# A change to a kernel

A Trainium2 kernel in raw Bass. Each change is traced through the code before it is run; then its result is given, and at the end why.

## The inputs

The reference program's inputs, by name, type and shape:

~~~text
L0_attn_x: float32 [4, 2048, 512]
L0_attn_log_tau: float32 [64]
L0_attn_log_dt: float32 []
L0_attn_mix: float32 [512, 64]
L0_attn_D: float32 [512]
L0_attn_norm1_w: float32 [512]
L0_attn_norm1_b: float32 [512]
L0_attn_norm2_w: float32 [512]
L0_attn_norm2_b: float32 [512]
L0_attn_fc1_w: float32 [2048, 512]
L0_attn_fc1_b: float32 [2048]
L0_attn_fc2_w: float32 [512, 2048]
L0_attn_fc2_b: float32 [512]
L0_ffn_w_freq_real: float32 [512, 512]
L0_ffn_w_freq_imag: float32 [512, 512]
L0_ffn_bias: float32 [512]
~~~

## The kernel

This version passes the check below. Parts that the changes do not touch are left out, as marked.

~~~python
from contextlib import ExitStack
import numpy as np
import concourse.bass as bass
from concourse import mybir
ALU = mybir.AluOpType
ACT = mybir.ActivationFunctionType
F32 = mybir.dt.float32
F16 = mybir.dt.float16
I32 = mybir.dt.int32
BF16 = mybir.dt.bfloat16
AX_X = mybir.AxisListType.X
AX_XY = mybir.AxisListType.XY
RMAX = bass.bass_isa.ReduceOp.max
P = 128
BATCH, TIME, C, HID, NST = 4, 2048, 512, 2048, 64
KC = C // P
HC = HID // P
TILES = BATCH * TIME // P
PER_BATCH = TIME // P
GT = 4
# ... lines 21 to 28 left out
BLK = 128
BLOCKS = C // BLK
# ... lines 31 to 33 left out
REG = 8192
def broadcast_rows(ap, n, parts=P):
    return bass.AP(tensor=ap.tensor, offset=0, ap=[[0, parts], [1, n]])
def build(nc, x, wr, wi, ffn_bias, fc1t, fc2t, fc1b, fc2b, n1w, n1b, n2w, n2b, dskip, mixt, log_tau, log_dt,
# ... lines 38 to 44 left out
    with ExitStack() as ctx:
        def sb(name, shape, dt):
            return ctx.enter_context(nc.sbuf_tensor(name, shape, dt))
        def sem(name):
            return ctx.enter_context(nc.semaphore(name))
        arena = sb("arena", [P, 5 * REG], F32)
        def area(start, cols):
            return arena[:, start:start + cols]
        ident = sb("ident", [P, P], F32)
        m_parts = sb("m_parts", [P, 2, KC, C], F16)
        ring = sb("ring", [P, 4, C], F32)
        taps = sb("taps", [P, 4, P, 2, OC], F16)
        half_bias = sb("half_bias", [P, C], F32)
        w1s = sb("w1s", [P, C], F32)
        b1s = sb("b1s", [P, C], F32)
        to_state = sb("to_state", [P, 2, P], F16)
        from_state = sb("from_state", [P, 2, P], F16)
        carry = sb("carry", [P, C], F32)
        mix_s = sb("mix_s", [P, C], F32)
        state_parts = sb("state_parts", [P, 2, C], F16)
        alpha1 = sb("alpha1", [P, TILES], F32)
# ... lines 66 to 72 stand in the diff
        peak_k = sb("peak_k", [P, KC], F32)
        n2ws = sb("n2ws", [P, KC], F32)
        sc = sb("sc", [P, 20 + HC], F32)
        bounds = sb("bounds", [P, 8], F32)
        ubias = sb("ubias", [P, GT], F32)
        b1n = sb("b1n", [P, HC], F32)
        b1p = sb("b1p", [P, HC], F32)
        colsb = sb("colsb", [P, HC + 2 * KC], F32)
# ... lines 81 to 84 left out
        zt = taps_flat[:, one_block:2 * one_block].rearrange("p (r s k t) -> p r s k t", r=2, s=2, k=KC)
# ... lines 86 to 88 left out
        uring = taps_flat[:, 2 * one_block:4 * one_block].bitcast(F32).rearrange("p (r c) -> p r c", r=GT)
        u_all = area(REG, 4 * REG).bitcast(F16).rearrange("p (b s c t) -> p b s c t", b=BLOCKS, s=2, c=BLK)
# ... lines 91 to 133 left out
        fc2_bias = b1s[:, :]
        z3 = ring
        def bank(i):
            return psum[:, i, :]
        def scale(i):
# ... lines 139 to 148 left out
        fc1_stored, b1n_stored, b1n_loaded = sem("fc1_stored"), sem("b1n_stored"), sem("b1n_loaded")
# ... lines 150 to 157 left out
        x_loaded = [sem(f"x_loaded{i}") for i in range(4)]
        x1_stored = [sem(f"x1_stored{i}") for i in range(4)]
        x_bn, x_aggr, x_var, x_rstd, x_coef = [sem(n) for n in ("x_bn", "x_aggr", "x_var", "x_rstd", "x_coef")]
        z_ready, zt_psum, zt_high, zt_low = [sem(n) for n in ("z_ready", "zt_psum", "zt_high", "zt_low")]
        ffn_psum, x1_ready, bias_split = sem("ffn_psum"), sem("x1_ready"), sem("bias_split")
        x1_bn, x1_aggr, x1_var, x1_rstd = [sem(n) for n in ("x1_bn", "x1_aggr", "x1_var", "x1_rstd")]
# ... lines 164 to 169 stand in the diff
        first_loaded = [sem(f"first_loaded{j}") for j in range(GT)]
        state_psum, state_scanned, state_mixed = sem("state_psum"), sem("state_scanned"), sem("state_mixed")
        state_high, state_low, state_zero = sem("state_high"), sem("state_low"), sem("state_zero")
        y_psum, y_staged = sem("y_psum"), sem("y_staged")
        y_stored = [[sem(f"y_stored{b}_{i}") for i in range(8 if b == 0 else 1)] for b in range(BLOCKS)]
        w1_loaded, fc2b_loaded = sem("w1_loaded"), sem("fc2b_loaded")
# ... lines 176 to 197 left out
        def is_first(g):
            return isinstance(g, int) and g == 0
        def is_last(g):
            return isinstance(g, int) and g == GROUPS - 1
        def rows(dram, g):
            return dram[bass.ds(g * (GT * P), GT * P), :].rearrange("(j p) c -> p j c", j=GT)
        def each_tile(eng, slot):
            def step(g, quad, q):
                for j in range(GT):
                    slot(g, quad, q, j)
            step(-1, -1, 3)
            for g in range(4):
                step(g, 0, g)
            with eng.Fori(1, QUADS - 1) as quad:
                for i in range(4):
# ... lines 213 to 218 stand in the diff
                self.g = g + over
                turns, self.q = divmod(q + over, 4)
                self.quad = quad + turns
                self.n = 4 * self.g + self.j
                self.real = not isinstance(g, int) or 0 <= self.g < GROUPS
        def at_least(eng, semaphore, value):
            if not (isinstance(value, int) and value <= 0):
                eng.wait_ge(semaphore, value)
        N_SMALLS = 13
        BIAS_STEPS = 12
# ... lines 229 to 232 left out
        A_STEPS = ("exp ln e_taps e_out e_in e_tile at0 at1 at2 at3 high0 high1 m0 high2 m1 high3 m2 m3 "
                   "bias").split()
# ... lines 235 to 239 left out
        def _(sp):
# ... lines 241 to 250 left out
            sp.dma_start(w1s[:, :], broadcast_rows(n1w, C)).then_inc(smalls_loaded, 16)
            sp.dma_start(b1s[:, :], broadcast_rows(n1b, C)).then_inc(smalls_loaded, 16)
            for dst, src in ((wr_sb, wr), (cos_sb, cos_t), (wi_sb, wi), (sin_sb, sin_t)):
                sp.dma_start(dst, src.rearrange("(k p) n -> p k n", p=P)).then_inc(tables_loaded, 16)
# ... lines 255 to 264 left out
            sp.dma_start(w1_dram, wsplit).then_inc(fc1_stored, 16)
            sp.wait_ge(taps_stored, 32)
            sp.dma_start(taps_dram, bass.AP(tensor=taps_one.tensor, offset=0,
                                            ap=[[0, COPIES], [1, OBLOCKS * TAPROWS * 2 * OC]]))\
              .then_inc(taps_copied, 16)
            sp.wait_ge(prep_a, A["bias"])
            sp.dma_start(b1n_dram, b1n_row).then_inc(b1n_stored, 16)
            sp.wait_ge(b1n_stored, 16)
# ... lines 273 to 276 left out
            def load(g, quad, q):
                sp.wait_ge(u_norm, 4 * g)
                sp.sem_inc(sp_gate, 1)
                sp.wait_ge(x1_stored[(q - 1) % 4], 16 * ((quad if q else quad - 1) + 1))
# ... lines 281 to 293 left out
            def load_taps(o):
                copy, row, per = OBLOCKS * TAPROWS * 2 * OC, 2 * OC, P // 2 // COPIES
                for part, cols in ((0, P), (1, P // 2)):
                    dst = taps[part * (P // 2):(part + 1) * (P // 2), o % 4, P - cols:P, :, :]\
# ... lines 298 to 300 left out
                    sp.dma_start(dst, src).then_inc(taps_loaded[o % 4], 16)
            sp.wait_ge(taps_copied, 16)
            sp.wait_ge(ffn_psum, TILES)
            load_taps(0)
            load_taps(1)
            sp.wait_ge(u_high, TILES)
# ... lines 307 to 340 left out
            for b in range(1, BLOCKS - 1):
# ... lines 342 to 347 left out
            for i in range(8):
                store_y(BLOCKS - 1, i)
            def load_y(g):
                sp.dma_start(ybuf, y_dram[bass.ds(g * GT, GT), :, :].rearrange("j p c -> p j c"))\
# ... lines 352 to 354 left out
            sp.wait_ge(y_stored[BLOCKS - 1][0], 16 * 8)
            sp.wait_ge(y_direct, 1)
            def step(g, pair, par):
                if not is_last(g):
                    sp.wait_ge(gt_psum, 4 * g + 4)
                    load_y(g + 1)
                    if not is_first(g):
                        sp.wait_ge(x2_ready, 4 * g)
                    load_r(g + 1, 1 - par)
                if not is_first(g):
# ... lines 365 to 372 left out
        def _(pool):
# ... lines 374 to 387 left out
                               pattern=[[-1, P]], channel_multiplier=1).then_inc(pool_set, 1)
            pool.memset(carry[:, 0:C:PER_BATCH], 0.0).then_inc(pool_set, 1)
            def reduce_peaks(i):
                pool.wait_ge(prep_v, V[f"peaks{i}" if i != 2 else "m3"])
                a, b = ((0, 4), (4, 5), (5, 9), (9, 11))[i]
# ... lines 393 to 405 stand in the diff
            for i in range(3):
                pool.memset(bias_rows[32 * i:32 * i + 1, :], 1.0).then_inc(bias_split, 1)
            pool.wait_ge(bias_split, 4)
            pool.wait_ge(prep_v, V["scales2"])
            pool.tensor_scalar(bias_rest, half_bias[:, :], scale(C_B), None, ALU.mult).then_inc(bias_split, 1)
            count = 5
            for at, n in ((slice(0, P), 1), (slice(32, 64), 1), (slice(64, P), 2)):
                for _ in range(n):
                    if at.start:
                        pool.wait_ge(bias_split, count)
                        pool.tensor_tensor(bias_rest[at, :], bias_rest[at, :], bias_parts[at, :], ALU.subtract)\
                            .then_inc(bias_split, 1)
                        count += 1
                    pool.wait_ge(bias_split, count)
# ... lines 420 to 445 stand in the diff
            pool.wait_ge(u_high, TILES)
            pool.wait_ge(u_low, TILES)
            pool.memset(taps[P // 2:P, :, 0:P // 2, :, :].rearrange("p r t s c -> p r (t s c)"), 0.0)\
                .then_inc(taps_zeroed, 1)
            def mix(o, i):
                pool.wait_ge(state_scanned, o + 1)
                pool.tensor_tensor(ring[:, i, :].rearrange("p (c t) -> p c t", c=OC),
                                   ring[:, i, :].rearrange("p (c t) -> p c t", c=OC),
                                   mix_s[:, bass.ds(o * OC, OC)].unsqueeze(2).to_broadcast([P, OC, TILES]),
# ... lines 455 to 461 left out
            def residual(g, par):
                pool.wait_ge(xm_var, g + 1)
                power(va[:, 1, :], va[:, 0, :], xm_rstd)
                for j in range(GT):
                    pool.wait_ge(r_sum, 4 * g + j + 1)
                    pool.tensor_tensor(rbuf[par][:, j, :], rbuf[par][:, j, :], fc2_bias, ALU.add)\
# ... lines 468 to 470 left out
            def step(g, pair, par):
                if not is_first(g):
                    for j in range(GT):
                        pool.wait_ge(z3_ready, 4 * (g - 1) + j + 1)
                        pool.tensor_tensor(x2buf[1 - par][:, j, :], x2buf[1 - par][:, j, :], half_bias[:, :],
                                           ALU.add).then_inc(x2b_ready, 1)
                if not is_last(g):
# ... lines 478 to 480 left out
                power(va[:, 4, :], va[:, 3, :], x2_rstd)
            each_group(pool, step)
            for j in range(GT):
                pool.wait_ge(z3_ready, 4 * (GROUPS - 1) + j + 1)
                pool.tensor_tensor(x2buf[1][:, j, :], x2buf[1][:, j, :], half_bias[:, :], ALU.add)\
                    .then_inc(x2b_ready, 1)
        @block.scalar
        def _(act):
# ... lines 489 to 491 left out
            act.activation(tmp_b, tmp_b, ACT.Ln, bias=1.0).then_inc(prep_a, 1)
            act.wait_ge(prep_v, V["dt"])
            act.wait_ge(pool_set, 9)
            act.activation(e_taps, steps, ACT.Exp, scale=neg_a[:, 64:65]).then_inc(prep_a, 1)
            act.activation(e_out, steps, ACT.Exp, scale=neg_a[:, 64:65], bias=neg_a[:, 64:65]).then_inc(prep_a, 1)
            act.activation(e_in, neg_a[:, 0:64], ACT.Exp, scale=left).then_inc(prep_a, 1)
            act.activation(e_tile, neg_a[:, 64:65], ACT.Exp, scale=float(P)).then_inc(prep_a, 1)
            for oc in range(KC):
# ... lines 500 to 503 left out
                act.activation(first_sb[:, 2 * (oc % 2), :], bank(b)[:, 0:HALF], ACT.Copy)
                act.activation(first_sb[:, 2 * (oc % 2) + 1, :], bank(b + 2)[:, 0:HALF], ACT.Copy)\
                   .then_inc(prep_a, 1)
            def m_even(i):
# ... lines 508 to 510 left out
                act.activation(even_sb[:, i % 2, :], bank(M_BANKS[i])[:, 0:HALF], ACT.Copy).then_inc(prep_a, 1)
            def w1_high(k):
                act.activation(wsplit_k[:, 0, k, :], wfull1[:, k, :], ACT.Copy, scale=n2ws[:, k:k + 1])\
# ... lines 514 to 523 left out
            def slot(g, quad, q, j):
                t = Tile(g, quad, q, j, 1)
                if t.real:
                    act.wait_ge(zt_psum, t.n + 1)
                    at_least(act, ffn_psum, t.n - 1)
                    act.activation(zt[:, t.j % 2, 0, :, :].rearrange("p k t -> p (k t)"), bank(t.j % 2), ACT.Copy)\
                       .then_inc(zt_high, 1)
                t = Tile(g, quad, q, j, 2)
                if t.real:
# ... lines 533 to 554 stand in the diff
                       .then_inc(prep_a, 1)
            each_tile(act, slot)
            def state_part(o, i):
                act.wait_ge(state_mixed, o + 1)
                at_least(act, y_psum, o - 1)
                src = ring[:, i, :].rearrange("p (c t) -> p c t", t=PER_BATCH)[:, :, 0:PER_BATCH - 1]
                dst = state_parts[:, i % 2, :].rearrange("p (c t) -> p c t", t=PER_BATCH)[:, :, 1:PER_BATCH]
                act.activation(dst, src, ACT.Copy).then_inc(state_high, 1)
            def stage_y(blk, o, i):
                act.wait_ge(y_psum, o + 1)
                stage = area(blk * REG, REG).rearrange("p (t c) -> p c t", c=BLK)
                act.activation(stage[:, bass.ds((o - blk * (BLK // OC)) * OC, OC), :],
                               bank(4 + i).rearrange("p (c t) -> p c t", c=OC), ACT.Copy, scale=scale(C_Y))\
                   .then_inc(y_staged, 1)
            def w2_high_part(h):
                act.activation(w2_sb[:, 0, bass.ds(h, 1), :], w2_full[:, bass.ds(h, 1), :], ACT.Copy,
                               scale=scale(S_W2)).then_inc(w2_high, 1)
# ... lines 572 to 589 left out
            def z2(g, j):
                act.wait_ge(xm_coef, g + 1)
                act.wait_ge(r_sum, 4 * g + j + 1)
                act.activation(ybuf[:, j, :], ybuf[:, j, :], ACT.Identity,
                               scale=va[:, 1, j:j + 1], bias=va[:, 2, j:j + 1]).then_inc(z2_ready, 1)
            def g_high(g, j):
                act.wait_ge(gt_psum, 4 * g + j + 1)
                act.activation(gt[:, 0, :, j * P:(j + 1) * P], bank(2 + j % 2).rearrange("p (k t) -> p k t", k=KC),
                               ACT.Copy).then_inc(gt_high, 1)
            def z3_norm(g, par):
                act.wait_ge(x2_coef, g + 1)
                for j in range(GT):
                    act.activation(z3[:, j, :], x2buf[par][:, j, :], ACT.Identity,
                                   scale=va[:, 4, j:j + 1], bias=va[:, 5, j:j + 1]).then_inc(z3_ready, 1)
            def z3_high(g, j):
                act.wait_ge(z3t_psum, 4 * g + j + 1)
                act.activation(z3t[:, j, 0, :, :].rearrange("p k t -> p (k t)"), bank(2 + j % 2), ACT.Copy)\
# ... lines 607 to 633 left out
        def _(dve):
            count = [0]
            def done(ins, name):
# ... lines 637 to 661 left out
            for half in range(2):
                ins = dve.scalar_tensor_tensor(out=to_state[:, 1, half * NST:(half + 1) * NST], in0=e_in,
# ... lines 664 to 672 left out
            ins = peak_of(3, b1s[:, :])
            done(ins, "peaks0")
            dve.wait_ge(peaks_reduced, 1)
            dve.scalar_tensor_tensor(out=bounds[:, 0:1], in0=peak_all[:, 2:3], scalar=23.0, in1=peak_all[:, 3:4],
                                     op0=ALU.mult, op1=ALU.add)
            done(dve.scalar_tensor_tensor(out=bounds[:, 1:2], in0=peak_all[:, 0:1], scalar=1024.0,
                                          in1=peak_all[:, 1:2], op0=ALU.mult, op1=ALU.add), "bound0")
            def exponents(n, src, name):
                dve.tensor_scalar(bounds[:, 0:n], src, 2.0 ** -100, None, ALU.max).then_inc(bounds_ready, 1)
                dve.wait_ge(bounds_ready, name + 1)
                done(dve.tensor_scalar(bounds[:, 0:n].bitcast(I32), bounds[:, 0:n].bitcast(I32), 0x7F800000, None,
                                       ALU.bitwise_and), f"e{name}")
                own(f"e{name}")
                done(dve.reciprocal(bounds[:, 4:4 + n], bounds[:, 0:n]), f"r{name}")
# ... lines 687 to 689 left out
            dve.tensor_scalar(scale(S_U), bounds[:, 4:5], 2.0 ** 14, None, ALU.mult)
            dve.tensor_scalar(scale(S_K), bounds[:, 5:6], 2.0 ** 14, None, ALU.mult)
            dve.tensor_scalar(scale(C_MIX), bounds[:, 5:6], 2.0 ** -16, None, ALU.mult)
            done(dve.tensor_scalar(scale(C_Y), bounds[:, 0:1], bounds[:, 1:2], 2.0 ** -28, ALU.mult, ALU.mult),
# ... lines 694 to 696 left out
            dve.tensor_scalar(w1s[:, :], w1s[:, :], scale(S_U), None, ALU.mult)
            done(dve.tensor_scalar(b1s[:, :], b1s[:, :], scale(S_U), None, ALU.mult), "vecs")
            dve.wait_ge(prep_pe, E["taps"])
            k_psum = bank(7).rearrange("p (b c) -> p b c", c=OC)
            k_out = taps_out.rearrange("p (b s c) -> p b s c", s=2, c=OC)
            done(dve.tensor_scalar(k_out[:, :, 0, :], k_psum, scale(S_K), None, ALU.mult), "k_high")
            own("k_high")
            done(dve.scalar_tensor_tensor(out=k_out[:, :, 1, :], in0=k_psum, scalar=scale(S_K),
                                          in1=k_out[:, :, 0, :], op0=ALU.mult, op1=ALU.subtract), "k_low")
            done(dve.tensor_scalar(mix_s[:, :], mix_s[:, :], scale(C_MIX), None, ALU.mult), "mixw")
            def moments(tiles, chain, bn_done, aggr_done, var_done, var_out, g, waits, some=range(GT)):
# ... lines 708 to 715 left out
                for j in range(GT):
                    ins = dve.bn_aggr(mv[:, chain, j, :], bn[:, chain, j, :])
                ins.then_inc(aggr_done, 1)
                dve.wait_ge(aggr_done, g + 1)
                dve.tensor_scalar(var_out, mv[:, chain, :, 1], EPS, None, ALU.add).then_inc(var_done, 1)
            def x_moments(g, quad, q, some):
                if 0 in some:
                    dve.wait_ge(x_loaded[q], 16 * quad + 16)
# ... lines 724 to 733 stand in the diff
                for dst, first, psum_term, sign in ((at_re, first_sb[:, 2 * (oc % 2), :], bank(b + 1), 1),
                                                    (at_im, first_sb[:, 2 * (oc % 2) + 1, :], bank(b + 3), -1)):
                    rest = dst[:, oc, C - 1:HALF - 1:-1]
                    if sign > 0:
                        dve.tensor_tensor(dst[:, oc, 0:HALF], first, psum_term[:, 0:HALF], ALU.add)
                        dve.tensor_tensor(rest, first[:, 1:HALF - 1], psum_term[:, 1:HALF - 1], ALU.subtract)
                    else:
                        dve.tensor_tensor(dst[:, oc, 0:HALF], first, psum_term[:, 0:HALF], ALU.subtract)
                        ins = dve.scalar_tensor_tensor(out=rest, in0=psum_term[:, 1:HALF - 1], scalar=-1.0,
                                                       in1=first[:, 1:HALF - 1], op0=ALU.mult, op1=ALU.subtract)
                done(ins, f"at{oc}")
            def peak_chunk(k):
                dve.wait_ge(fc1_loaded, 16)
                done(dve.tensor_reduce(peak_k[:, k:k + 1], wfull1[:, k, :], AX_X, ALU.max,
# ... lines 748 to 756 left out
            done(dve.tensor_tensor(peak_k[:, :], peak_k[:, :], colsb[:, HC:HC + KC], ALU.mult), "pkw")
            own("pkw")
            done(peak_of(4, peak_k[:, :]), "peaks1")
# ... lines 760 to 762 left out
            dve.tensor_scalar(scale(C_W1), bounds[:, 0:1], 2.0 ** -14, None, ALU.mult)
            done(dve.tensor_scalar(n2ws[:, :], colsb[:, HC:HC + KC], bounds[:, 4:5], 2.0 ** 14, ALU.mult, ALU.mult),
                 "scales1")
            x_moments(0, 0, 0, range(GT))
            def m_whole(i):
                dve.wait_ge(prep_a, A[f"m{i}"])
                odd = bank(M_BANKS[i] + 1)
                dve.tensor_tensor(m_full[:, i, 0:HALF], even_sb[:, i % 2, :], odd[:, 0:HALF], ALU.add)
                dve.tensor_tensor(m_full[:, i, C - 1:HALF - 1:-1], even_sb[:, i % 2, 1:HALF - 1],
                                  odd[:, 1:HALF - 1], ALU.subtract).then_inc(m_written, 1)
                dve.wait_ge(m_written, i + 1)
                done(peak_of(5 + i, m_full[:, i, :]), f"m{i}")
            def w1_low(k):
                dve.wait_ge(prep_a, A[f"high{k}"])
                done(dve.scalar_tensor_tensor(out=wsplit_k[:, 1, k, :], in0=wfull1[:, k, :],
                                              scalar=n2ws[:, k:k + 1], in1=wsplit_k[:, 0, k, :],
# ... lines 779 to 785 stand in the diff
            w1_low(2)
            m_whole(3)
            dve.wait_ge(peaks_reduced, 3)
            done(dve.tensor_reduce(bounds[:, 2:3], peak_all[:, 5:9], AX_X, ALU.max), "bound2")
            own("bound2")
            exponents(1, bounds[:, 2:3], 2)
            dve.tensor_scalar(scale(S_M), bounds[:, 4:5], 2.0 ** 14, None, ALU.mult)
            dve.tensor_scalar(scale(C_B), bounds[:, 4:5], 2.0 ** 14 * 2 * C, None, ALU.mult)
            done(dve.tensor_scalar(scale(C_M), bounds[:, 0:1], 2.0 ** -14 * 0.5 / C, None, ALU.mult), "scales2")
# ... lines 795 to 797 left out
            done(dve.tensor_scalar(m_flat[:, 0, :], m_src, scale(S_M), None, ALU.mult), "mhigh")
            own("mhigh")
            done(dve.scalar_tensor_tensor(out=m_flat[:, 1, :], in0=m_src, scalar=scale(S_M), in1=m_flat[:, 0, :],
                                          op0=ALU.mult, op1=ALU.subtract), "mlow")
            w1_low(3)
            def v_variance(g):
                dve.wait_ge(x1_rstd, g + 1)
                dve.tensor_tensor(va[:, 5, :], mv[:, 1, :, 1], va[:, 4, :], ALU.mult).then_inc(v_var0, 1)
                dve.wait_ge(v_var0, 3 * g + 1)
                dve.tensor_tensor(va[:, 5, :], va[:, 5, :], va[:, 4, :], ALU.mult).then_inc(v_var0, 1)
                dve.wait_ge(v_var0, 3 * g + 2)
                dve.tensor_scalar(va[:, 5, :], va[:, 5, :], EPS, None, ALU.add).then_inc(v_var, 1)
                at = bass.ds(4 * g, GT)
                dve.tensor_copy(alpha1[:, at], va[:, 4, :])
                dve.scalar_tensor_tensor(out=beta1[:, at], in0=mv[:, 1, :, 0], scalar=-1.0, in1=va[:, 4, :],
# ... lines 813 to 829 stand in the diff
                    dve.tensor_tensor(zt[:, t.j % 2, 1, :, :].rearrange("p k t -> p (k t)"), bank(t.j % 2),
                                      zt[:, t.j % 2, 0, :, :].rearrange("p k t -> p (k t)"), ALU.subtract)\
                       .then_inc(zt_low, 1)
                t = Tile(g, quad, q, j, -1)
                if t.real:
                    def x1(i):
                        dve.wait_ge(ffn_psum, t.n + 1)
                        dve.scalar_tensor_tensor(out=xbuf[t.q][:, t.j, :], in0=bank(2 + t.j % 2), scalar=scale(C_M),
                                                 in1=xbuf[t.q][:, t.j, :], op0=ALU.mult, op1=ALU.add)\
                           .then_inc(x1_ready, 1)
                        dve.wait_ge(x1_ready, t.n + 1)
# ... lines 841 to 848 stand in the diff
                    at = bass.ds(t.n, 1)
                    dve.tensor_tensor(u_all[:, :, 1, :, at],
                                      uring[:, t.j, :].rearrange("p (b c o) -> p b c o", b=BLOCKS, o=1),
                                      u_all[:, :, 0, :, at], ALU.subtract).then_inc(u_low, 1)
            each_tile(dve, slot)
            firsts = state_parts[:, :, :].rearrange("p i (c t) -> p i c t", t=PER_BATCH)[:, :, :, 0:1]
            dve.memset(firsts, 0.0).then_inc(state_zero, 1)
            def scan(o, i):
                dve.wait_ge(state_psum, o + 1)
                at_least(dve, state_low, o - 3)
                dve.tensor_tensor_scan(ring[:, i, :], carry[:, :], bank(i), 0.0, ALU.mult, ALU.add)\
                   .then_inc(state_scanned, 1)
            def low_part(o, i):
                dve.wait_ge(state_high, o + 1)
                src = ring[:, i, :].rearrange("p (c t) -> p c t", t=PER_BATCH)[NST:P, :, 0:PER_BATCH - 1]
                dst = state_parts[:, i % 2, :].rearrange("p (c t) -> p c t", t=PER_BATCH)[NST:P, :, 1:PER_BATCH]
                dve.tensor_tensor(dst, src, dst, ALU.subtract).then_inc(state_low, 1)
            def w2_peak(h, i):
                dve.tensor_reduce(w2_peak_cols[:, bass.ds(h, 1)], w2_full[:, bass.ds(h, 1), :], AX_XY, ALU.max,
                                  apply_absolute_value=True).then_inc(w2_peaks, 1)
            def w2_scales():
                dve.wait_ge(w2_peaks, HC + 1)
                peak_of(9, w2_peak_cols)
                done(peak_of(10, b1p[:, :]), "peaks3")
                dve.wait_ge(peaks_reduced, 4)
                dve.tensor_copy(bounds[:, 2:3], peak_all[:, 9:10])
                done(dve.scalar_tensor_tensor(out=bounds[:, 3:4], in0=peak_all[:, 4:5], scalar=float(C),
                                              in1=peak_all[:, 10:11], op0=ALU.mult, op1=ALU.add), "bound3")
                own("bound3")
                exponents(2, bounds[:, 2:4], 3)
                dve.tensor_scalar(scale(S_W2), bounds[:, 4:5], 2.0 ** 14, None, ALU.mult)
                dve.tensor_scalar(scale(S_H), bounds[:, 5:6], 2.0 ** 14, None, ALU.mult)
                done(dve.tensor_scalar(scale(C_2), bounds[:, 0:1], bounds[:, 1:2], 2.0 ** -28, ALU.mult,
                                       ALU.mult), "scales3")
                own("scales3")
            def w2_low_part(h):
                dve.wait_ge(w2_high, h + 1)
                dve.scalar_tensor_tensor(out=w2_sb[:, 1, bass.ds(h, 1), :], in0=w2_full[:, bass.ds(h, 1), :],
                                         scalar=scale(S_W2), in1=w2_sb[:, 0, bass.ds(h, 1), :],
                                         op0=ALU.mult, op1=ALU.subtract).then_inc(w2_low, 1)
            def quad_of_eights(q, first=False):
                for i in range(4):
# ... lines 891 to 893 left out
                    if isinstance(q, int) and PEAKS <= q < PEAKS + 4:
# ... lines 895 to 902 left out
            dve.tensor_tensor(b1p[:, :], b1n[:, :], colsb[:, 0:HC], ALU.add).then_inc(w2_peaks, 1)
# ... lines 904 to 917 left out
            def mixed(g, j, pair, par):
# ... lines 919 to 923 left out
                dve.scalar_tensor_tensor(out=ybuf[:, j, :], in0=rbuf[par][:, j, :],
                                         scalar=alpha1[:, bass.ds(4 * g + j, 1)], in1=ybuf[:, j, :],
                                         op0=ALU.mult, op1=ALU.add).then_inc(xm_sum, 1)
                dve.wait_ge(xm_sum, 4 * g + j + 1)
                ins = dve.bn_stats(bn[:, 0, j, :], ybuf[:, j, :])
                if j == GT - 1:
# ... lines 930 to 936 left out
                    dve.tensor_scalar(va[:, 0, :], mv[:, 0, :, 1], EPS, None, ALU.add).then_inc(xm_var, 1)
# ... lines 938 to 943 left out
            def residual(g, j, par):
                dve.scalar_tensor_tensor(out=rbuf[par][:, j, :], in0=ybuf[:, j, :],
                                         scalar=beta1[:, bass.ds(4 * g + j, 1)], in1=rbuf[par][:, j, :],
                                         op0=ALU.add, op1=ALU.add).then_inc(r_sum, 1)
# ... lines 948 to 977 left out
            def step(g, pair, par):
# ... lines 979 to 1002 left out
                def x2(j):
# ... lines 1004 to 1007 left out
                    dve.scalar_tensor_tensor(out=x2buf[par][:, j, :], in0=bank(4 + j % 2), scalar=scale(C_2),
                                             in1=rbuf[par][:, j, :], op0=ALU.mult, op1=ALU.add)\
                       .then_inc(x2_ready, 1)
                    dve.wait_ge(x2_ready, 4 * g + j + 1)
                moments(x2buf[par], 1, x2_bn, x2_aggr, x2_var, va[:, 3, :], g, x2)
# ... lines 1013 to 1019 left out
        def _(pe):
# ... lines 1021 to 1023 left out
            pe.matmul(bank(7), e_taps[0:NST, :], mix_s[0:NST, :], start=True, stop=False)
            pe.matmul(bank(7), onehot, drow, start=False, stop=True).then_inc(prep_pe, 1)
            pe.wait_ge(tables_loaded, 16 * 4)
            for oc in range(KC):
# ... lines 1028 to 1031 left out
                for i, (w, f) in enumerate(((wr_sb, cos_sb), (wi_sb, sin_sb), (wr_sb, sin_sb), (wi_sb, cos_sb))):
                    for k in range(KC):
                        last = pe.matmul(bank(4 * (oc % 2) + i)[:, 0:HALF], w[:, k, oc * P:(oc + 1) * P],
# ... lines 1035 to 1037 left out
            for i in range(KC):
                if i == 3:
                    pe.wait_ge(prep_v, V["m0"])
                for odd, (a, f) in enumerate(((at_re, cos_sb), (at_im, sin_sb))):
                    for k in range(KC):
                        last = pe.matmul(bank(M_BANKS[i] + odd)[:, 0:HALF], a[:, k, i * P:(i + 1) * P],
                                         f[:, k, :], start=(k == 0), stop=(k == KC - 1))
                last.then_inc(prep_pe, 1)
            def bias(n):
                for k in range(KC):
                    last = pe.matmul(bank(4 + n)[0:1, :], colsb[:, HC + KC + k:HC + KC + k + 1],
                                     wfull1[:, k, n * C:(n + 1) * C], start=(k == 0), stop=(k == KC - 1))
                last.then_inc(prep_pe, 1)
            pe.wait_ge(prep_v, V["m1"])
            bias(0)
            bias(1)
            PASSES = ((0, 0), (0, 1), (1, 0))
            def transposes(dst, src, done):
# ... lines 1056 to 1062 stand in the diff
                        last = pe.matmul(dst, act_parts[:, a, k, :], m_parts[:, b, k, :], start=(n == 0),
# ... lines 1064 to 1069 stand in the diff
            def slot(g, quad, q, j):
                t = Tile(g, quad, q, j, 1)
                if t.real:
                    pe.wait_ge(z_ready, t.n + 1)
                    at_least(pe, zt_low, t.n - 1)
                    transposes(bank(t.j % 2), ring[:, t.j, :], zt_psum)
# ... lines 1076 to 1087 stand in the diff
            def states(blk, o, i):
                at_least(pe, state_scanned, o + blk * (BLK // OC) - 3)
                for n, (a, b) in enumerate(PASSES):
                    off = (blk * 2 + b) * BLK * TILES
                    last = pe.matmul(bank(i), to_state[:, a, :],
                                     u_flat[:, bass.ds(o * (OC * TILES) + off, OC * TILES)],
                                     start=(n == 0), stop=(n == 2))
                last.then_inc(state_psum, 1)
            def inside(blk, o, i, buf):
                at_least(pe, y_staged, o + blk * (BLK // OC) - 3)
                for c in range(OC):
                    for n, (a, b) in enumerate(PASSES):
                        off = (blk * 2 + b) * BLK * TILES + c * TILES
                        pe.matmul(bank(4 + i)[:, c * TILES:(c + 1) * TILES], taps[:, buf, :, a, c],
                                  u_flat[:, bass.ds(o * (OC * TILES) + off, TILES)],
                                  start=(c == 0 and n == 0), stop=False, skip_group_check=True)
            def between(oo, i):
                pe.wait_ge(state_high, oo + 1)
                pe.wait_ge(state_low, oo + 1)
                for part in range(2):
                    last = pe.matmul(bank(4 + i), from_state[:, part, :], state_parts[:, i % 2, :], start=False,
                                     stop=(part == 1), skip_group_check=True)
                last.then_inc(y_psum, 1)
            pe.wait_ge(u_high, TILES)
# ... lines 1112 to 1116 left out
            def four(blk, q, n_ahead):
                for buf in range(4):
# ... lines 1119 to 1121 left out
                    elif blk < BLOCKS - 1:
# ... lines 1123 to 1126 left out
            for blk in range(BLOCKS):
# ... lines 1128 to 1132 left out
            def turn_z2(g, j):
                pe.wait_ge(z2_ready, 4 * g + j + 1)
                if is_first(g):
# ... lines 1136 to 1231 left out
~~~

## The check

Each version is built for the chip and then run in the instruction-level simulator with its race detector on. The run must end, and the outputs must be finite and agree with the reference within bounds. A version can fail by a data race, a semaphore race, a deadlock, NaN or inf, wrong values, a read of memory that it has not written, or a refusal by the build. The simulator fills memory that was never written with NaN and refuses most reads of bytes that still belong to an earlier tile. The race detector takes semaphore waits and drains, with what follows from them, as order. Queue order serves between TensorE's matmuls and transposes, except in the row-tile case below; on another engine it does not order a compute instruction's write after an earlier compute instruction's read, whatever the distance. It also counts as data races, when nothing orders them, two engines on one PSUM bank and 32-partition quadrant, reads included; two matmuls from different row tiles of one tiling mode into one bank and quadrant; and two Pool instructions in which different Q7 cores both read or both write the same 16 partitions, the cores being counted from each operand's start partition. A wait on an engine's compute instruction covers its earlier compute instructions. Most reads of SBUF or PSUM bytes last written under another tensor's name are refused, padding included.

## Change 1, to the kernel above

~~~diff
--- before.py
+++ after.py
@@ -66,7 +66,7 @@
         beta1 = sb("beta1", [P, TILES], F32)
         mv = sb("mv", [P, 2, GT, 2], F32)
         bn = sb("bn", [P, 2, GT, 6], F32)
-        va = sb("va", [P, 8, GT], F32)
+        va = sb("va", [P, 10, GT], F32)
         mhalf = sb("mhalf", [P, GT], F32)
         peak = sb("peak", [P, 16], F32)
         peak_all = sb("peak_all", [P, 16], F32)
@@ -164,6 +164,7 @@
         v_var0, v_var, v_rstd, u_coef = sem("v_var0"), sem("v_var"), sem("v_rstd"), sem("u_coef")
         u_norm, u_weighted, u_done, u_high, u_low = [sem(n) for n in
                                                      ("u_norm", "u_weighted", "u_done", "u_high", "u_low")]
+        u_last_weighted, u_last = sem("u_last_weighted"), sem("u_last")
         taps_loaded = [sem(f"taps_loaded{i}") for i in range(4)]
         taps_zeroed = sem("taps_zeroed")
         y_direct = sem("y_direct")
@@ -213,6 +214,7 @@
                     step(4 * quad + i, quad, i)
             for g in range(GROUPS - 4, GROUPS + LAG):
                 step(g, g // 4, g % 4)
+        X_RSTD, X_SHIFT = (1, 8), (2, 9)
         class Tile:
             def __init__(self, g, quad, q, j, d):
                 over, self.j = divmod(j + d, GT)
@@ -393,13 +395,13 @@
                 pool.partition_all_reduce(peak_all[:, a:b], peak[:, a:b], P, RMAX).then_inc(peaks_reduced, 1)
             def power(dst, src, done):
                 pool.tensor_tensor(dst, src, mhalf[:, :], ALU.pow).then_inc(done, 1)
-            def x_power(g):
+            def x_power(g, q):
                 pool.wait_ge(x_var, g + 1)
-                at_least(pool, z_ready, 4 * g)
-                power(va[:, 1, :], va[:, 0, :], x_rstd)
+                at_least(pool, z_ready, 4 * (g - 1))
+                power(va[:, X_RSTD[q % 2], :], va[:, 0, :], x_rstd)
             reduce_peaks(0)
             reduce_peaks(1)
-            x_power(0)
+            x_power(0, 0)
             reduce_peaks(2)
             pool.memset(bias_rows, 0.0).then_inc(bias_split, 1)
             pool.wait_ge(bias_split, 1)
@@ -420,26 +422,24 @@
                     pool.tensor_copy(bias_parts[at, :], bias_rest[at, :]).then_inc(bias_split, 1)
                     count += 1
             assert count == BIAS_STEPS
+            pool.wait_ge(bias_split, BIAS_STEPS)
             def slot(g, quad, q, j):
+                t = Tile(g, quad, q, j, -7)
+                if t.real and not is_last(t.g):
+                    pool.wait_ge(u_norm, t.n + 1)
+                    pool.tensor_tensor(uring[:, t.j, :], uring[:, t.j, :], w1s[:, :], ALU.mult)\
+                        .then_inc(u_weighted, 1)
+                    pool.wait_ge(u_weighted, t.n + 1)
+                    pool.tensor_tensor(uring[:, t.j, :], uring[:, t.j, :], b1s[:, :], ALU.add).then_inc(u_done, 1)
                 before, after = Tile(g, quad, q, j, -GT), Tile(g, quad, q, j, GT)
+                if j == 0 and after.real and not is_first(after.g):
+                    x_power(after.g, after.q)
                 if j == 0 and before.real:
                     pool.wait_ge(x1_var, before.g + 1)
                     power(va[:, 4, :], va[:, 3, :], x1_rstd)
-                if j == 1:
-                    if before.real:
-                        pool.wait_ge(v_var, before.g + 1)
-                        power(va[:, 6, :], va[:, 5, :], v_rstd)
-                    if after.real and not is_first(after.g):
-                        x_power(after.g)
-                t = Tile(g, quad, q, j, -6)
-                if t.real:
-                    pool.wait_ge(u_norm, t.n + 1)
-                    pool.tensor_tensor(uring[:, t.j, :], uring[:, t.j, :], w1s[:, :], ALU.mult)\
-                        .then_inc(u_weighted, 1)
-                t = Tile(g, quad, q, j, -7)
-                if t.real:
-                    pool.wait_ge(u_weighted, t.n + 1)
-                    pool.tensor_tensor(uring[:, t.j, :], uring[:, t.j, :], b1s[:, :], ALU.add).then_inc(u_done, 1)
+                if j == 1 and before.real:
+                    pool.wait_ge(v_var, before.g + 1)
+                    power(va[:, 6, :], va[:, 5, :], v_rstd)
             pool.wait_ge(prep_v, V["vecs"])
             each_tile(pool, slot)
             pool.wait_ge(ffn_psum, TILES)
@@ -533,22 +533,26 @@
                     act.wait_ge(x_coef, t.g + 1)
                     at_least(act, zt_psum, t.n - 3)
                     act.activation(ring[:, t.j, :], xbuf[t.q][:, t.j, :], ACT.Identity,
-                                   scale=va[:, 1, t.j:t.j + 1], bias=va[:, 2, t.j:t.j + 1]).then_inc(z_ready, 1)
+                                   scale=va[:, X_RSTD[t.q % 2], t.j:t.j + 1],
+                                   bias=va[:, X_SHIFT[t.q % 2], t.j:t.j + 1]).then_inc(z_ready, 1)
+                t = Tile(g, quad, q, j, -8)
+                if t.real:
+                    if isinstance(t.n, int) and t.n == 0:
+                        act.wait_ge(fc1_stored, 16)
+                        act.wait_ge(b1n_stored, 16)
+                    if is_last(t.g):
+                        act.wait_ge(u_last, t.j + 1)
+                    else:
+                        act.wait_ge(u_done, t.n + 1)
+                    act.activation(u_all[:, :, 0, :, bass.ds(t.n, 1)],
+                                   uring[:, t.j, :].rearrange("p (b c o) -> p b c o", b=BLOCKS, o=1), ACT.Copy)\
+                       .then_inc(u_high, 1)
                 t = Tile(g, quad, q, j, -6)
                 if t.real:
                     act.wait_ge(u_coef, t.g + 1)
                     at_least(act, u_low, t.n - 3)
                     act.activation(uring[:, t.j, :], xbuf[t.q][:, t.j, :], ACT.Identity,
                                    scale=va[:, 7, t.j:t.j + 1], bias=ubias[:, t.j:t.j + 1]).then_inc(u_norm, 1)
-                t = Tile(g, quad, q, j, -8)
-                if t.real:
-                    if isinstance(t.n, int) and t.n == 0:
-                        act.wait_ge(fc1_stored, 16)
-                        act.wait_ge(b1n_stored, 16)
-                    act.wait_ge(u_done, t.n + 1)
-                    act.activation(u_all[:, :, 0, :, bass.ds(t.n, 1)],
-                                   uring[:, t.j, :].rearrange("p (b c o) -> p b c o", b=BLOCKS, o=1), ACT.Copy)\
-                       .then_inc(u_high, 1)
                 if isinstance(g, int) and (g, j) == (1, 0):
                     act.wait_ge(prep_pe, E["bias3"])
                     act.activation(b1n_row.rearrange("o (b n) -> o b n", b=4), psum[0:1, 4:8, :], ACT.Copy)\
@@ -724,10 +728,10 @@
                 if GT - 1 in some:
                     at_least(dve, x_rstd, g)
                 moments(xbuf[q], 0, x_bn, x_aggr, x_var, va[:, 0, :], g, lambda j: None, some)
-            def x_shift(g):
+            def x_shift(g, q):
                 dve.wait_ge(x_rstd, g + 1)
-                dve.scalar_tensor_tensor(out=va[:, 2, :], in0=mv[:, 0, :, 0], scalar=-1.0, in1=va[:, 1, :],
-                                         op0=ALU.mult, op1=ALU.mult).then_inc(x_coef, 1)
+                dve.scalar_tensor_tensor(out=va[:, X_SHIFT[q % 2], :], in0=mv[:, 0, :, 0], scalar=-1.0,
+                                         in1=va[:, X_RSTD[q % 2], :], op0=ALU.mult, op1=ALU.mult).then_inc(x_coef, 1)
             def a_transposed(oc):
                 dve.wait_ge(prep_a, A[f"at{oc}"])
                 b = 4 * (oc % 2)
@@ -779,7 +783,7 @@
                                               op0=ALU.mult, op1=ALU.subtract), f"low{k}")
             w1_low(0)
             m_whole(0)
-            x_shift(0)
+            x_shift(0, 0)
             w1_low(1)
             m_whole(1)
             m_whole(2)
@@ -813,17 +817,13 @@
                                          op0=ALU.mult, op1=ALU.mult).then_inc(v_var0, 1)
             def u_coefs(g):
                 dve.wait_ge(v_rstd, g + 1)
+                at_least(dve, u_norm, 4 * g)
                 dve.wait_ge(v_var0, 3 * g + 3)
                 dve.tensor_tensor(va[:, 7, :], va[:, 4, :], va[:, 6, :], ALU.mult)
                 dve.tensor_tensor(ubias[:, :], beta1[:, bass.ds(4 * g, GT)], va[:, 6, :], ALU.mult)\
                    .then_inc(u_coef, 1)
             def slot(g, quad, q, j):
-                before, after = Tile(g, quad, q, j, -GT), Tile(g, quad, q, j, GT)
-                if j == 2:
-                    if after.real and not is_first(after.g):
-                        x_shift(after.g)
-                    if before.real:
-                        u_coefs(before.g)
+                before, after, later = [Tile(g, quad, q, j, d) for d in (-GT, GT, 2 * GT)]
                 t = Tile(g, quad, q, j, 1)
                 if t.real:
                     dve.wait_ge(zt_high, t.n + 1)
@@ -841,8 +841,21 @@
                     moments(xbuf[t.q], 1, x1_bn, x1_aggr, x1_var, va[:, 3, :], t.g, x1, [t.j])
                 if j == 1 and before.real:
                     v_variance(before.g)
-                if j < 2 and after.real and not is_first(after.g):
-                    x_moments(after.g, after.quad, after.q, [2 * j, 2 * j + 1])
+                if j == 1 and after.real and not is_first(after.g):
+                    x_shift(after.g, after.q)
+                if j == 2 and before.real:
+                    u_coefs(before.g)
+                if j == 3 and later.real:
+                    x_moments(later.g, later.quad, later.q, [0, 1])
+                if j == 0 and after.real and not is_first(after.g):
+                    x_moments(after.g, after.quad, after.q, [2, 3])
+                t = Tile(g, quad, q, j, -7)
+                if t.real and is_last(t.g):
+                    dve.wait_ge(u_norm, t.n + 1)
+                    dve.tensor_tensor(uring[:, t.j, :], uring[:, t.j, :], w1s[:, :], ALU.mult)\
+                       .then_inc(u_last_weighted, 1)
+                    dve.wait_ge(u_last_weighted, t.j + 1)
+                    dve.tensor_tensor(uring[:, t.j, :], uring[:, t.j, :], b1s[:, :], ALU.add).then_inc(u_last, 1)
                 t = Tile(g, quad, q, j, -8)
                 if t.real:
                     dve.wait_ge(u_high, t.n + 1)
@@ -1056,7 +1069,7 @@
                 for k in range(KC):
                     last = pe.transpose(dst[:, k * P:(k + 1) * P], src[:, k * P:(k + 1) * P], ident[:, :])
                 last.then_inc(done, 1)
-            def ffn(dst, act_parts, done, bias=False):
+            def ffn(dst, act_parts, done, bias=False, wait_for_bias=False):
                 n = 0
                 for k in range(KC):
                     for a, b in PASSES:
@@ -1064,6 +1077,8 @@
                                          stop=(n == 3 * KC - 1 and not bias))
                         n += 1
                 if bias:
+                    if wait_for_bias:
+                        pe.wait_ge(bias_split, BIAS_STEPS)
                     last = pe.matmul(dst, bias_rows, bias_parts, start=False, stop=True)
                 last.then_inc(done, 1)
             pe.wait_ge(prep_v, V["m3"])
@@ -1076,12 +1091,12 @@
                 t = Tile(g, quad, q, j, 0)
                 if isinstance(t.n, int) and t.n == 0:
                     pe.wait_ge(prep_v, V["mlow"])
-                    pe.wait_ge(bias_split, BIAS_STEPS)
                 if t.real:
                     pe.wait_ge(zt_high, t.n + 1)
                     pe.wait_ge(zt_low, t.n + 1)
                     at_least(pe, x1_ready, t.n - 1)
-                    ffn(bank(2 + t.j % 2), zt[:, t.j % 2, :, :, :], ffn_psum, bias=True)
+                    ffn(bank(2 + t.j % 2), zt[:, t.j % 2, :, :, :], ffn_psum, bias=True,
+                        wait_for_bias=isinstance(t.n, int) and t.n == 0)
                 if isinstance(g, int) and g == 0 and j in (0, 1):
                     bias(2 + j)
             each_tile(pe, slot)
~~~

### Trace

**Step 1. Inventory of the diff.**
- `va` grows from 8 to 10 rows of `GT`.
- New semaphores: `u_last_weighted`, `u_last`.
- `X_RSTD`/`X_SHIFT` pick rows 1, 2 or 8, 9 by `q % 2`.
- - Pool: `x_power` gets a parity and a looser `z_ready` wait; a wait on `bias_split` is added; the multiply of u moves to d=-7, where the add already was, and both are now without the last group; the powers are reordered.
- ACT: z reads the parity rows; `u_high` goes before `u_norm` and waits on `u_last` for the last group.
- DVE: `x_shift` gets a parity and moves to j=1; `x_moments` is split between 2·GT and GT ahead; `u_coefs` gains a wait; the last group's u operations arrive.
- PE: the `bias_split` wait moves before the bias matmul of tile 0.

**Step 2. Space.** `u_all` holds `OC*TILES` per 512-column bank, so OC = 8. In bytes per partition: arena 163840, ident 512, m_parts 8192, ring 8192, taps 16384, three C vectors 6144, to/from_state 1024, carry and mix_s 4096, state_parts 2048, alpha1/beta1 512, mv 64, bn 192, va 160, small tensors 592. The sum is 211952, against about 212,800 (about 208 KiB). The margin is about 900 and the growth is 32. Any allocation in the omitted lines is not known. Index 9 is inside 10 rows.

**Step 3. Parity rows.** Slot s = 4g+j. Group G's parity equals its q parity, since q = G mod 4. `x_power(G)` overwrites the row of G-2. Are its readers finished? The last is z of tile 4(G-1)-1, and `at_least(pool, z_ready, 4 * (g - 1))` needs exactly 4(G-1). For G=2 the value is 4, so tiles 0..3 have read row 1. `x_shift(G-2)` also read that row; `x_var >= G+1` comes from a later DVE instruction and covers it. `x_shift(G)` writes row 2 or 9 after `x_rstd >= G+1`, which inherits the pool's z_ready wait. Rows 8 and 9 are first read by group 1, after `x_power(1)` and `x_shift(1)` in step 0. Closed.

**Step 4. Split moments.** Group 0 is done in the prologue. Group 1: at g=-1, j=3, `later` has over = 2, so g=1, q=1, quad=0, and it does [0,1]; at g=0, j=0, `after` does [2,3]. Group 6 at g=4, j=3 and g=5, j=0 works with q=2 and quad=1. Group 15: g=13, j=3 and g=14, j=0. At g=14, j=3 `later` is 16, not real. Each is done once.

The bn rows: [0,1] of G+1 are written at slot 4G-1, and aggregation of G ran at 4G-4, followed by `dve.wait_ge(aggr_done, g + 1)`. No overlap. `mv[:, 0]` of G is read by `x_shift(G)` at 4G-3. Aggregation of G+1 at slot 4G follows a DVE wait on `zt_high` of tile 4G, whose z waited for `x_coef >= G+1`. Queue order is not needed. `va[:, 0]` is guarded by `at_least(dve, x_rstd, g)`.

**Step 5. Earlier need for x.** Does DVE slot 4g+3, which wants group g+2, wait in a circle? The waits of `load` show that load(g) fills `xbuf[(q-1)%4]`, group g+3. Load(g-1) needs u_norm 4g-4, that is tile 4g-5 in ACT slot 4g+1. That precedes the need. At the start SP waits `A["bias"]`, produced in ACT slot 4. DVE slot 7 wants group 3, which is later. Even if group 2 were loaded after that wait, ACT slot 4 needs ffn_psum 4 and zt_psum 6; these need zt_low 4 and x1_ready 2, both from DVE slot 2, and x_coef 2 from slot 1. Nothing there needs DVE slot 3.

Group 1 is wanted at slot -1, one slot sooner. It cannot have been loaded behind `A["bias"]`, since z(4) in ACT slot 2 already needed it. Its exact waits are left out.

**Step 6. Cycle over one middle group.** Pool slot 4g: tile 4g-7 needs u_norm from ACT slot 4g-1, which needs `u_coefs(g-2)` in DVE slot 4g-2. Then `x_power(g+1)` needs x_var from DVE slot 4g, which waits on x_rstd g+1 from pool slot 4g-4. Then x1 power. DVE slot 4g+1: `v_variance` needs that x1_rstd and `x_shift` needs x_rstd. Pool slot 4g+1: tile 4g-6 needs ACT slot 4g; then v_rstd. DVE slot 4g+2: `u_coefs(g-1)` needs v_rstd g and u_norm 4g-4, whose last tile 4g-5 is in ACT slot 4g+1. ACT slot 4g+2: z(4g+4) needs x_coef g+2, given in slot 4g+1. Every edge goes back or to an earlier place in the slot. The u_high in DVE slot 4g is for tile 4g-8, whose u_done is from pool slot 4g-1. No cycle.

**Step 7. `va[:, 7]` and ubias.** `u_coefs(g)` overwrites what u_norm tiles 4g-4..4g-1 read. `at_least(dve, u_norm, 4 * g)` covers the last one. Rows 4 and 6: pool overwrites them after `x1_var` and `v_var`, both DVE instructions later than the previous group's readers. Safe.

**Step 8. u ring and order on ACT.** u_norm(n) in slot n+6 rewrites slot n%4 after u_low n-3, so tile n-4 is finished (DVE slot n+4). In slot s, u_high(s-8) and u_norm(s-6) use different ring slots. Pool's second operation waits `u_weighted >= n+1`, so its in-place read sees finished data.

**Step 9. Last group.** `is_last` holds for tiles 60..63, reached in slots 67..70, all unrolled; in the Fori g is a register and stays at or below 11. Pool does n = 0..59, so u_weighted ends at 60. DVE counts 1..4 on both new semaphores, each with one producer. For tile 60: u_norm is ACT slot 66, DVE operates in slot 67, u_high in ACT slot 68 waits `u_last >= 1`, and u_low in DVE slot 68. The operands are fp32 in SBUF, legal for DVE. w1s and b1s were finished at "vecs", with DVE's own waits between.

Does anything still expect u_done or u_weighted at 64? The printed consumers use `u_high` and `u_low` at TILES. Reloading b1s as `fc2_bias` is in omitted SP lines; u_high 64 covers both engines' reads, but the wait used there is not visible.

**Step 10. Bias.** Increments: 1, then 4, then 5, copies and subtractions to 12, so the new pool wait is met. On PE, tile 0 runs twelve matmuls into bank 2, which need m_parts ("mlow" kept) and zt. Only the last matmul reads `bias_rows` and `bias_parts`, and `pe.wait_ge(bias_split, BIAS_STEPS)` stands just before it. Later tiles follow in PE order. Transposes of tile 1 stood before the old wait too, so consumers gain no earlier start except bank 2's first write; readers of bank 2 still wait on ffn_psum, counted after the bias. A pause inside an accumulation group leaves the written-bits alone.

**Step 11. Weighing.** No fault follows from the printed lines. The riskiest new access is pool's earlier overwrite of the x rstd rows, closed by `at_least(pool, z_ready, 4 * (g - 1))` with two rows. Left over are omitted waits: group 1's load and the b1s reload, where a fault would be a hang. A pass is expected.

Verdict before the run: it passes the check (chance of passing: 84 in 100).

### Result

The version passed the check.

## Why change 1 passed

A near version failed with a data race:

~~~text
RaceCondition: Single-core race (core 0)
WRITE(va) without proper synchronization with prior op READ(va) which is Activation instruction #269, but this WRITE is only synchronized with Activation instructions through #268.
Prior Instruction I-2013 : ACT Activation wait:S[u_low]>=56 out=[dt.float32@taps_set+3584:[[4096, 128], [1, 512]]] in=[dt.float32@arena_set+5632:[[40960, 128], [1, 512]], dt.float32@ubias_set+3:[[4, 128], [1, 1]], dt.float32@va_set+31:[[40, 128], [1, 1]], 0] func=ActivationFunctionType.Identity  update:S[u_norm]++1
[cut]
~~~

From that version to this one:

~~~diff
--- before.py
+++ after.py
@@ -818,4 +818,5 @@
             def u_coefs(g):
                 dve.wait_ge(v_rstd, g + 1)
+                at_least(dve, u_norm, 4 * g)
                 dve.wait_ge(v_var0, 3 * g + 3)
                 dve.tensor_tensor(va[:, 7, :], va[:, 4, :], va[:, 6, :], ALU.mult)
~~~

The delicate place is `u_coefs`, which rewrites `va[:, 7]` and `ubias` while ACT may still be reading the previous group's values.

In the kernel before the change, ACT issued `u_norm` of tile s-6 before `u_high` of tile s-8. DVE's `u_high` wait in slot 4g+5 therefore also covered `u_norm` of tile 4g-1. The change swaps them, so that wait reaches only tile 4g-2; Pool's `v_rstd` path reaches only 4g-2 too.

Up to group 14, the `zt_high` wait for tile 4g+7, now ahead of `u_coefs(g)` in slot 4g+6, covers the read. For group 15 that would be tile 67, which is not real.

The near version's message fits exactly. Its read has `wait:S[u_low]>=56`, so n-3 = 56 and n = 59. `va_set+31` is row 7, column 3. DVE was ordered only through #268, likely tile 57's `u_high`, which ACT issues just before tile 59's `u_norm` and which DVE waits for in slot 65; the unordered write is likely that of `u_coefs(15)`. The added `at_least(dve, u_norm, 4 * g)` waits for 60, past tile 59. The rule, from the check: a wait on an engine's compute instruction covers, of that engine's own compute instructions, only it and the earlier ones.

On a chip. No chip run of this version is shown, and a pass in the simulator leaves that open.

The trace in hindsight. The forecast was right. Step 7 decided it: "`at_least(dve, u_norm, 4 * g)` covers the last one" is true, since for group 15 the value 60 includes tile 59. It did not find that the ACT swap had removed the old cover.

Step 11 is false in "the b1s reload, where a fault would be a hang": a reload of `b1s` under too weak a wait would overwrite bytes still being read, a data race. The other numbers recount correctly, the 211952 bytes and the bias count of 12 among them.

Steps 2, 5 and 9 left doubts on omitted lines: other allocations, group 1's load and the `b1s` reload. The pass settles all three for the build and simulator.

To carry over. When two instructions on one engine swap places, list every wait elsewhere that covered the earlier one through the later one, and test it at the last group, where waits tied to real tiles drop out.
